# A change to a kernel

A Trainium2 kernel in raw Bass. Each change is traced through the code before it is run; then its result is given, and at the end why.

## The inputs

The reference program's inputs, by name, type and shape:

~~~text
x: float32 [64, 64, 128]
ctx_1024: float32 [64, 64, 128]
mask_BxS2_fk1: float32 [64, 64]
mask_BxS2_ik0: int32 [64, 64]
L0_xattn_Wq: float32 [128, 1024]
L0_xattn_Wk: float32 [128, 1024]
L0_xattn_Wv: float32 [128, 1024]
L0_xattn_Wo: float32 [1024, 128]
L0_ffn_rW1: float32 [128, 512]
L0_ffn_rb1: float32 [512]
L0_ffn_rW2: float32 [512, 512]
L0_ffn_rb2: float32 [512]
L0_ffn_rW3: float32 [512, 8]
L0_ffn_rb3: float32 [8]
L0_ffn_eW1: float32 [8, 128, 512]
L0_ffn_eb1: float32 [8, 512]
L0_ffn_eW2: float32 [8, 512, 128]
L0_ffn_eb2: float32 [8, 128]
L1_xattn_q_w: float32 [128, 128]
L1_xattn_q_b: float32 [128]
L1_xattn_k_w: float32 [128, 128]
L1_xattn_k_b: float32 [128]
L1_xattn_v_w: float32 [128, 128]
L1_xattn_v_b: float32 [128]
L1_ffn_kernel: bfloat16 [128, 128]
L1_ffn_input_scale: float32 [1]
L1_ffn_kernel_scale: float32 [1]
L1_ffn_bias: bfloat16 [128]
L2_xattn_Wq: float32 [128, 128]
L2_xattn_bq: float32 [128]
L2_xattn_Wk: float32 [128, 128]
L2_xattn_bk: float32 [128]
L2_xattn_Wv: float32 [128, 128]
L2_xattn_bv: float32 [128]
L2_xattn_Wo: float32 [128, 128]
L2_xattn_bo: float32 [128]
L2_ffn_router_w: float32 [8, 128]
L2_ffn_w1: float32 [8, 512, 128]
L2_ffn_b1: float32 [8, 512]
L2_ffn_w2: float32 [8, 128, 512]
L2_ffn_b2: float32 [8, 128]
L3_xattn_q_w: float32 [128, 128]
L3_xattn_q_b: float32 [128]
L3_xattn_k_w: float32 [128, 128]
L3_xattn_k_b: float32 [128]
L3_xattn_v_w: float32 [128, 128]
L3_xattn_v_b: float32 [128]
L3_xattn_o_w: float32 [128, 128]
L3_xattn_o_b: float32 [128]
L3_ffn_router_w: float32 [8, 128]
L3_ffn_experts_bias: float32 [8]
L3_ffn_w1: float32 [8, 128, 256]
L3_ffn_w3: float32 [8, 128, 256]
L3_ffn_w2: float32 [8, 256, 128]
L3_ffn_sw1: float32 [1, 128, 256]
L3_ffn_sw3: float32 [1, 128, 256]
L3_ffn_sw2: float32 [1, 256, 128]
~~~

## The kernel

This version passes the check below. Parts that the changes do not touch are left out, as marked.

~~~python
import itertools
from contextlib import ExitStack
import numpy as np
import concourse.bass as bass
from concourse import mybir
F32 = mybir.dt.float32
F32R = mybir.dt.float32r
BF16 = mybir.dt.bfloat16
U32 = mybir.dt.uint32
I32 = mybir.dt.int32
ALU = mybir.AluOpType
ACT = mybir.ActivationFunctionType
AX = mybir.AxisListType.X
P = 128
SEQ = 64
D = 128
TOKENS = 64 * SEQ
TILES = TOKENS // P
HEADS = 16
PAIRS = HEADS // 2
# ... lines 21 to 30 left out
GROUPS = {
    "ident": [("ident", [P, P], F32)],
    "wide_q": [("mask_f_col", [P, TILES], F32), ("wide_wq", [P, 1024], F32)],
# ... lines 34 to 46 stand in the diff
              ("attn3_bk", [P, 1], F32), ("attn3_bv", [P, P], F32), ("attn3_bo", [P, P], F32)],
    "moe_const": [("numbers", [P, EXPERTS], F32), ("earlier", [P, P], F32), ("slot_key", [P, 2 * CAPACITY], F32)],
# ... lines 49 to 62 left out
class Step:
# ... lines 64 to 67 left out
    def at(self, k, c):
        rest = k * self.off + c
        if self.i is None:
            return rest
        by = self.i * (self.stride * k)
        return by + rest if rest >= 0 else by - (-rest)
# ... lines 74 to 78 left out
    def parity(self):
# ... lines 80 to 86 left out
    at = u.at(k, c)
# ... lines 88 to 93 left out
        self.banks = stack.enter_context(nc.psum_tensor("banks", [P, 8 * 512], F32))
        self.bank = [self.banks[:, 512 * n:512 * n + 512] for n in range(8)]
# ... lines 96 to 99 left out
        self.apart, self.half, self.var = (self.sb("norm_" + n, [P, TILES]) for n in ("apart", "half", "var"))
# ... lines 101 to 107 left out
    def sb(self, name, shape, dt=F32, stack=None):
        return (stack or self.stack).enter_context(self.nc.sbuf_tensor(name, shape, dt))
# ... lines 110 to 122 left out
def add_and_norm(core, dve, added, u, y, base):
    x_u = tile_of(core.x, u)
    core.nc.vector.tensor_tensor(x_u, y, base if base is not None else x_u, ALU.add).then_inc(added, 1)
# ... lines 126 to 129 left out
def norm_links(core, dve, tiles):
# ... lines 131 to 133 left out
    mean, rstd, apart, half, var = (v[:, tiles] for v in (core.mean, core.rstd, core.apart, core.half, core.var))
# ... lines 135 to 175 left out
def normalize(core, u, out, rstd, sem, k=1, c=0):
    at = u.at(k, c)
    one = slice(at, at + 1) if isinstance(at, int) else bass.ds(at, 1)
    ins = core.nc.vector.tensor_scalar(out, tile_of(core.x, u, k, c), core.mean[:, one], rstd[:, one],
                                       ALU.subtract, ALU.mult)
    if sem is not None:
        ins.then_inc(sem, 1)
def allocate(core, names, stack=None):
    for group in names:
        core.groups[group] = GROUPS[group]
        core.loaded[group] = core.sem("loaded_" + group)
        core.loads[group] = DMA_INC * len(GROUPS[group])
        for name, shape, dt in GROUPS[group]:
# ... lines 189 to 195 left out
        for name, shape, _ in GROUPS[group]:
# ... lines 197 to 216 left out
        ins = core.nc.vector.bn_stats(core.stats[:, t], core.x[:, t])
# ... lines 218 to 220 left out
def wide_attention(core, later):
    nc, args, w = core.nc, core.args, core.w
    hd = 64
    scale = hd ** -0.5
    GROUP, SLOTS, MASKS, KEPT, LAG = 4, 2, 3, 3, 6
    TOK = GROUP * P
    N_GROUPS = TILES // GROUP
    with ExitStack() as stack:
        sb = lambda name, shape, dt=F32: core.sb("wide_" + name, shape, dt, stack)
# ... lines 230 to 242 left out
        probs_t, heads_t = (w[name][:].rearrange("p (f t) -> p f t", f=PAIRS) for name in ("wide_wq", "wide_wv"))
        probs = [sb("probs0", [P, PAIRS, 2, SEQ])[:], sb("probs1", [P, PAIRS, 2, SEQ])[:], w["wide_wk"][:].rearrange("p (f h k) -> p f h k", f=PAIRS, h=2)]
        top = sb("top", [P, 2, PAIRS])
        total, total_safe = sb("total", [P, PAIRS, 2]), sb("total_safe", [P, PAIRS, 2])
        inverse = sb("inverse", [P, PAIRS, 2])
# ... lines 248 to 258 left out
        ht_taken, made_y, added = sem("ht_taken"), sem("made_y"), sem("added")
# ... lines 260 to 263 left out
        t_bank, y_bank = core.bank[4], core.bank[5]
        half = lambda n: slice(SEQ * n, SEQ * n + SEQ)
# ... lines 266 to 274 left out
        with nc.Block() as block:
# ... lines 276 to 342 left out
            def _(dve):
# ... lines 344 to 392 left out
                for s in range(TILES + LAG):
# ... lines 394 to 442 left out
                    if inside(d) and d % GROUP == GROUP - 1:
# ... lines 444 to 449 left out
                        dve.wait_ge(added, g + 1)
# ... lines 451 to 454 left out
            def _(act):
                arrived(core, act, "wide_q")
                nc.scalar.copy(wq_high[:], w["wide_wq"][:]).then_inc(split_high, 1)
                act.wait_ge(query_ready, 2)
                for s in range(TILES + LAG):
# ... lines 460 to 470 left out
                    if s == 0:
                        arrived(core, act, "wide_k")
                        nc.scalar.copy(wk_high[:], w["wide_wk"][:]).then_inc(split_high, 1)
                    if inside(d):
                        for n in range(2):
# ... lines 476 to 481 left out
                            nc.scalar.copy(heads_t[:, :, half(n)], by_pair(o_bank[n])).then_inc(ht_taken, 1)
                    if inside(e):
# ... lines 484 to 488 left out
                        nc.scalar.copy(probs_t[:, 0:4].rearrange("p f t -> p (f t)"), t_bank[:]).then_inc(pt_taken, 1)
# ... lines 490 to 494 left out
                    if inside(e):
                        act.wait_ge(pt_made, 2 * e + 2)
                        nc.scalar.copy(probs_t[:, 4:8].rearrange("p f t -> p (f t)"), t_bank[:]).then_inc(pt_taken, 1)
                    if inside(p):
                        for n in range(2):
                            act.wait_ge(q_made, 2 * p + 1 + n)
                            nc.scalar.copy(q_t[p % 2][:, n], p_bank[n][:]).then_inc(q_taken, 1)
# ... lines 502 to 506 left out
                    if starts_group(s):
                        act.wait_ge(xt_made, g + 1)
                        nc.scalar.copy(x_high[:], t_bank[:]).then_inc(high_taken, 1)
# ... lines 510 to 514 left out
                        nc.scalar.copy(ctx_high[g % SLOTS][:, TOK:], ctx[g % SLOTS][:, 0:SEQ]).then_inc(ctx_high_ready, 1)
                    if s == TILES - 2:
                        arrived(core, act, "moe0")
                        nc.scalar.copy(core.rw1_high[:], w["moe0_rw1"][:]).then_inc(router_high, 1)
                    if s == TILES + LAG - 1:
                        act.wait_ge(next_turned, 1)
                        nc.scalar.copy(core.x_high[:], t_bank[:]).then_inc(next_high, 1)
                    if s == 1:
                        arrived(core, act, "wide_v")
                        nc.scalar.copy(wv_high[:], w["wide_wv"][:]).then_inc(split_high, 1)
            @block.tensor
            def _(pe):
                arrived(core, pe, "ident")
                for _ in range(WARMING):
                    nc.tensor.matmul(o_bank[1][:, 0:P], w["ident"][:], w["ident"][:], start=True, stop=True)
# ... lines 530 to 557 left out
                for s in range(TILES + LAG):
                    p, b, c, e, d = stages(s)
                    if inside(b):
# ... lines 561 to 565 left out
                        rows, keys = q_t[b % 2], k_t[b % 2]
# ... lines 567 to 599 left out
                    if inside(d):
                        arrived(core, pe, "wide_later")
                        pe.wait_ge(ht_taken, 2 * d + 2)
                        if d % GROUP == 0 and d >= GROUP:
                            pe.wait_ge(added, d // GROUP)
# ... lines 605 to 628 left out
                            ins = nc.tensor.transpose(t_bank[:, t * P:(t + 1) * P], xhat[:, t], w["ident"][:])
                        ins.then_inc(xt_made, 1)
                    if inside(e):
                        pe.wait_ge(pt_taken, 2 * e + 2)
                        pe.wait_ge(v_taken, 4 * (e // 2) + 4)
                        if e >= 1:
                            pe.wait_ge(ht_taken, 2 * e)
                        pe.sem_inc(settled, 1)
                        for t in range(GROUP):
                            for f in range(2):
                                for h2 in range(2):
                                    for n in range(2):
                                        m, rows = 2 * t + f, half(h2 ^ n)
# ... lines 642 to 650 left out
                            ins = nc.tensor.transpose(t_bank[:, t * P:(t + 1) * P], core.xhat[:, t], w["ident"][:])
# ... lines 652 to 658 left out
    at = u.at(2, 0)
    span = slice(at, at + 2) if isinstance(at, int) else bass.ds(at, 2)
    return buffer[:, span, :]
def narrow_attention(core, name, over_keys, masked_keys, later=(), early=True):
    nc, w, args = core.nc, core.w, core.args
    hd = D // HEADS
# ... lines 665 to 670 left out
    with ExitStack() as stack:
        sb = lambda n, shape, dt=F32: core.sb(f"{name}_{n}", shape, dt, stack)
# ... lines 673 to 680 left out
        top = sb("top", [P, 4, 8] if over_keys else [P, 2, 32])
        probs = [sb(f"probs{n}", [P, 2, HEADS, SEQ]) for n in range(2)]
        inverse = sb("inverse", [P, 2 * HEADS])
# ... lines 684 to 690 left out
        if over_keys:
            probs_t = [sb(f"probs_t{n}", [P, PAIRS, P]) for n in range(2)]
            v_bd = [sb(f"v_bd{n}", [P, 2, 2, PAIRS, 2, hd + 1]) for n in range(2)]
            heads = sb("heads", [P, 2, P])
            heads_t = sb("heads_t", [P, 2, P])
        else:
# ... lines 697 to 705 stand in the diff
        last_stats = sem("last_stats")
        norm_ready = sem("norm_ready")
# ... lines 708 to 711 left out
        top_turned, top_taken, lowered = sem("top_turned"), sem("top_taken"), sem("lowered")
        v_made, v_taken = sem("v_made"), sem("v_taken")
        pt_made, pt_taken, headed = sem("pt_made"), sem("pt_taken"), sem("headed")
        halved, summed, inverted, scaled, normed = sem("halved"), sem("summed"), sem("inverted"), sem("scaled"), sem("normed")
        ht_made, ht_taken, made_y = sem("ht_made"), sem("ht_taken"), sem("made_y")
        based_ready, added, duo_stats_made = sem("based_ready"), sem("added"), sem("duo_stats_made")
# ... lines 718 to 726 stand in the diff
        with nc.Block() as block:
            @block.sync
# ... lines 729 to 745 left out
            def _(pool):
                if over_keys:
                    for n in range(2):
                        nc.gpsimd.memset(v_bd[n][:], 0.0).then_inc(zeroed, 1)
# ... lines 750 to 755 left out
                else:
                    for n in range(2):
                        nc.gpsimd.memset(v_bd[n][:], 0.0).then_inc(zeroed, 1)
# ... lines 759 to 761 left out
                def base(u):
                    if u.past(2):
                        pool.wait_ge(added, u.at(1, -1))
# ... lines 765 to 767 left out
                def spread_columns(u):
                    if masked_keys:
                        if u.past(2):
                            pool.wait_ge(scored, u.at(1, -1))
                        nc.gpsimd.tensor_copy(mask_stage[u.parity][:], duo_of(w["minus_huge"], u)).then_inc(mask_staged, 1)
# ... lines 773 to 775 left out
                    shape = [P, 4, 2 * P]
# ... lines 777 to 779 left out
                def add_halves(u):
# ... lines 781 to 783 left out
                    part = probs[u.parity][:, 0]
                    nc.gpsimd.tensor_tensor(halves[:], part[:, :, 0:SEQ // 2], part[:, :, SEQ // 2:SEQ], ALU.add
                                            ).then_inc(halved, 1)
                def scale_values(u):
# ... lines 788 to 803 stand in the diff
                        if p.inside(DUOS):
                            spread_columns(p)
# ... lines 806 to 818 left out
            def _(dve):
                def shifts(tiles):
                    nc.vector.scalar_tensor_tensor(shift[:, tiles], core.mean[:, tiles], -1.0, core.rstd[:, tiles],
                                                   ALU.mult, ALU.mult).then_inc(norm_ready, 1)
# ... lines 823 to 834 stand in the diff
                else:
                    nc.vector.tensor_copy(constant[:], w[name + "_bo"][:]).then_inc(const_ready, 1)
# ... lines 837 to 865 left out
                def take_outputs(f):
                    dve.wait_ge(made_y, f.at(1, 1))
                    dve.wait_ge(based_ready, f.at(1, 1))
                    nc.vector.tensor_tensor(duo_of(core.x, f).rearrange(flat), y_bank[:, 256:512],
                                            based[f.parity][:].rearrange(flat), ALU.add).then_inc(added, 1)
                    duo_stats(f)
                def sums(c):
                    dve.wait_ge(exped, c.at(2, 2))
                    nc.vector.tensor_reduce(total[:, HEADS:2 * HEADS], probs[c.parity][:, 1], AX, ALU.add).then_inc(summed, 1)
                    dve.wait_ge(halved, c.at(1, 1))
# ... lines 876 to 882 stand in the diff
                        dve.wait_ge(pt_made, b.at(4, -4))
                    dve.wait_ge(topped, b.at(1, 1))
                    for t in range(2):
                        scored_part = core.banks[:, 0:4 * 512].rearrange("p (j t g k) -> p t j g k", j=4, t=2, k=SEQ)[:, t]
                        ins = nc.vector.tensor_tensor(
                            probs[b.parity][:, t].rearrange("p (j g) k -> p j g k", j=4), scored_part,
                            top[:].rearrange("p j (t g) -> p t j g", t=2)[:, t].unsqueeze(3).to_broadcast([P, 4, 4, SEQ]),
                            ALU.subtract).then_inc(shifted, 1)
# ... lines 891 to 897 stand in the diff
                def body(s):
                    f, a, c, b, p = stages(s)
# ... lines 900 to 911 left out
                    if f.inside(DUOS):
                        pv = h_bank[:, 0:2 * HEADS * (hd + 1)].rearrange("p (n d) -> p n d", d=hd + 1)
                        dve.wait_ge(headed, f.at(2, 2))
                        nc.vector.reciprocal(inverse[:], pv[:, :, hd]).then_inc(inverted, 1)
                        dve.wait_ge(inverted, f.at(1, 1))
                        nc.vector.tensor_tensor(
                            heads[:].rearrange("p t (h d) -> p (t h) d", d=hd), pv[:, :, 0:hd],
                            inverse[:].unsqueeze(2).to_broadcast([P, 2 * HEADS, hd]), ALU.mult).then_inc(normed, 1)
                        if not projects:
                            dve.wait_ge(normed, f.at(1, 1))
                            dve.wait_ge(based_ready, f.at(1, 1))
                            nc.vector.tensor_tensor(duo_of(core.x, f), heads[:], based[f.parity][:], ALU.add).then_inc(added, 1)
# ... lines 924 to 931 left out
                def duo_stats(f):
                    dve.wait_ge(added, f.at(1, 1))
# ... lines 934 to 941 left out
            def _(act):
                arrived(core, act, name)
                act.wait_ge(norm_ready, 1)
                def normalise(s):
                    if s.past(2):
                        act.wait_ge(xt_made, s.at(1, -1))
                    for t in range(2):
                        at = s.at(2, t)
                        one = slice(at, at + 1) if isinstance(at, int) else bass.ds(at, 1)
                        ins = nc.scalar.activation(xhat[s.parity][:, t], tile_of(core.x, s, 2, t), ACT.Identity,
                                                   bias=shift[:, one], scale=core.rstd[:, one])
                    ins.then_inc(xhat_ready, 1)
# ... lines 954 to 960 stand in the diff
                        act.wait_ge(norm_ready, 2)
                    if f.inside(DUOS) and projects and over_keys:
                        act.wait_ge(ht_made, f.at(1, 1))
                        nc.scalar.copy(heads_t[:].rearrange(flat), h_bank[:, 0:256]).then_inc(ht_taken, 1)
                    if p.inside(DUOS):
                        act.wait_ge(xt_made, p.at(1, 1))
                        nc.scalar.copy(x_t[:], p_bank[:, 0:256]).then_inc(xt_taken, 1)
# ... lines 968 to 986 left out
                    if p.inside(DUOS):
                        nc.scalar.activation(row_t[p.parity][:].rearrange(flat), p_bank[:, 0:256], ACT.Identity,
                                             bias=w[row_b][:, 0:1]).then_inc(qk_taken, 1)
                    if a.inside(DUOS) and not over_keys:
# ... lines 991 to 997 stand in the diff
                            act.wait_ge(headed, b.at(1, -1))
                        for n in range(2):
                            act.wait_ge(lowered, b.at(2, 1 + n))
                            nc.scalar.activation(
                                probs[b.parity][:, :, 8 * n:8 * n + 8].rearrange("p t (j g) k -> p j t (g k)", j=2),
# ... lines 1003 to 1008 left out
                    if b.inside(DUOS):
                        if over_keys:
# ... lines 1011 to 1015 left out
                            for h2 in range(2):
                                rows = slice(SEQ * h2, SEQ * h2 + SEQ)
# ... lines 1018 to 1027 left out
            def _(pe):
                arrived(core, pe, "ident", name)
                if name == "attn3":
                    nc.tensor.matmul(y_of(0), w["attn3_bv"][:], w["attn3_wo"][:], start=True, stop=True).then_inc(const_made, 1)
                arrived(core, pe, "route")
                keep_warm(core, s_bank[3], 10)
                if not over_keys:
                    pe.wait_ge(weighted, 1)
                pe.wait_ge(const_ready, 1)
                half = lambda b: slice(SEQ * b, SEQ * b + SEQ)
                def scores(u):
# ... lines 1039 to 1044 left out
                    for t in range(2):
# ... lines 1046 to 1051 left out
                        for b in range(2):
                            for j, r in enumerate(row_tiles):
                                at = t * P + SEQ * b
                                ins = nc.tensor.matmul(out(j, b), row_t[u.parity][r, t, half(b)], col_bd[r, :, at:at + SEQ],
                                                       start=not masked_keys and (over_keys or t == 0), stop=over_keys,
                                                       skip_group_check=not over_keys)
                    ins.then_inc(scored, 1)
# ... lines 1059 to 1065 stand in the diff
                    pe.wait_ge(top_taken, u.at(2, 1 + n))
                    for b in range(2):
                        for j in range(2 * n, 2 * n + 2):
                            r = slice(32 * j, 32 * j + 32)
                            ins = nc.tensor.matmul(s_bank[j][half(b), :], top_t[r, half(b)], w["row_pick"][r, :],
                                                   start=False, stop=True, skip_group_check=True)
# ... lines 1072 to 1075 left out
                        ins = nc.tensor.transpose(h_bank[:, t * P:(t + 1) * P], heads[:, t], w["ident"][:])
# ... lines 1077 to 1084 left out
                        ins = nc.tensor.transpose(p_bank[:, t * P:(t + 1) * P], xhat[u.parity][:, t], w["ident"][:])
# ... lines 1086 to 1099 left out
                def outputs(u):
                    pe.wait_ge(ht_taken, u.at(1, 1))
                    if over_keys:
                        for t in range(2):
                            ins = nc.tensor.matmul(y_of(t), heads_t[:, t], w[name + "_wo"][:], start=True, stop=True)
                    else:
# ... lines 1106 to 1115 stand in the diff
                    pe.wait_ge(ctx_landed[u.off % 4], u.minus(u.off % 4).at(4, DMA_INC))
                    context = ctx[u.off % 4][:].rearrange(flat)
                    rows, cols = (x_t[:], context) if over_keys else (context, x_t[:])
                    nc.tensor.matmul(p_bank[:, 256:512], w[col_w][:], cols, start=True, stop=True)
                    nc.tensor.matmul(p_bank[:, 0:256], w[row_w][:], rows, start=True, stop=True).then_inc(projected, 1)
# ... lines 1121 to 1138 left out
                def attend(u, t):
                    if t == 0:
                        pe.wait_ge(v_taken, u.at(1, 1))
                        if u.past(1):
                            if projects:
                                pe.wait_ge(added, u.at(1, 0))
                            else:
                                pe.wait_ge(normed, u.at(1, 0))
                    for n in range(2):
                        pe.wait_ge(pt_taken, u.at(4, 2 * t + n + 1))
                        for g in range(4):
                            f = 4 * n + g
                            for b in range(2):
                                at = (t * PAIRS + f) * 2 * (hd + 1)
                                ins = nc.tensor.matmul(h_bank[half(b), at:at + 2 * (hd + 1)], probs_t[t][:, f, half(b)],
                                                       v_bd[u.parity][:, t, b, f].rearrange("p h d -> p (h d)"),
# ... lines 1155 to 1172 stand in the diff
                    if b.inside(DUOS):
                        scores(b)
# ... lines 1175 to 1210 left out
    at = u.at(UNIT, 0)
# ... lines 1212 to 1230 left out
    nc.vector.tensor_copy(core.ident_bf[:], w["ident"][:])
# ... lines 1232 to 1257 left out
def fp8_product(core):
    nc, w = core.nc, core.w
    with ExitStack() as stack:
        sb = lambda n, shape, dt=F32: core.sb("fp8_" + n, shape, dt, stack)
# ... lines 1262 to 1273 left out
        y_summed, added, stats_made = sem("y_summed"), sem("added"), sem("stats_made")
        t_bank, y_bank = core.bank[0:2], core.bank[2:4]
# ... lines 1276 to 1278 left out
        with nc.Block() as block:
            @block.vector
            def _(dve):
# ... lines 1282 to 1315 left out
                def stats(u):
                    dve.wait_ge(added, u + 1)
# ... lines 1318 to 1337 left out
            def _(pool):
                arrived(core, pool, "fp8")
                for u in range(UNITS):
                    pool.wait_ge(y_cast, u + 1)
                    if u >= 2:
                        pool.wait_ge(added, u - 1)
# ... lines 1344 to 1347 left out
                    nc.gpsimd.tensor_tensor(x_of(u), x_of(u), y_biased[u % 2][:], ALU.add).then_inc(added, 1)
            @block.scalar
            def _(act):
# ... lines 1351 to 1372 left out
                def take_turned(u):
# ... lines 1374 to 1376 left out
                    nc.scalar.copy(x_qt[u % 2][:], t_bf[u % 2]).then_inc(xt_taken, 1)
                def cast_unit(u):
# ... lines 1379 to 1381 left out
                    nc.scalar.activation(y_bf[u % 2][:], y_bank[u % 2][:], ACT.Copy, scale=product[:, 0:1]).then_inc(y_cast, 1)
# ... lines 1383 to 1411 left out
def unit_stats(core, dve, added, u):
    dve.wait_ge(added, u.at(1, 1))
    dve.wait_ge(added, 1)
# ... lines 1415 to 1422 left out
STAGED = 8
TO_HIDDEN, TO_OUTPUT = 2, 5
DEEP = 4
ACT_TILES = 5
def sparse_experts(core, name, out=None):
# ... lines 1428 to 1435 left out
    rows = nc.dram_tensor(name + "_rows", (TOKENS, D), F32).ap()
    by_token = lambda ap: ap.rearrange("(p t) c -> p t c", p=P)
    choices = 2 * TILES
    with ExitStack() as stack:
        sb = lambda n, shape, dt=F32: core.sb(f"{name}_{n}", shape, dt, stack)
# ... lines 1441 to 1452 left out
        before = sb("before", [P, 2, (TILES + 1) * EXPERTS], BF16)
# ... lines 1454 to 1490 left out
        known, leaned, weighted = sem("known"), sem("leaned"), sem("weighted")
# ... lines 1492 to 1499 left out
        turn_bank, hid_bank, y_bank = core.bank[0:2], core.bank[2:6], core.bank[6:8]
# ... lines 1501 to 1508 left out
        with nc.Block() as block:
# ... lines 1510 to 1532 left out
            def _(dve):
# ... lines 1534 to 1553 left out
                shape = [P, TILES, EXPERTS]
# ... lines 1555 to 1718 left out
                    nc.tensor.transpose(logits_bank[2 * u // UNITS][:, at:at + P], logits_t[u % 2][:], w["ident"][:]).then_inc(logits_made, 1)
# ... lines 1720 to 1725 left out
                            ins = nc.tensor.transpose(core.bank[u % 2][:, t * P:(t + 1) * P], xhat[u % 4][:, t], w["ident"][:])
# ... lines 1727 to 1763 left out
                        nc.tensor.transpose(turn_bank[b % 2][:, 0:P], x_rows[b % GATHERS][:], w["ident"][:]).then_inc(turned, 1)
# ... lines 1765 to 1784 left out
ROW = P + 4
QUAD = 4
QUADS = TILES // QUAD
SLOT_SPACE = EXPERTS * TOKENS + BLOCKS * P
# ... lines 1789 to 1791 left out
        sb = lambda n, shape, dt=F32: core.sb("moe3_" + n, shape, dt, stack)
# ... lines 1793 to 1832 left out
def attention_into_experts(core, d, out):
    nc, w, args = core.nc, core.w, core.args
    name = "attn3"
    hd = D // HEADS
# ... lines 1837 to 1847 left out
    with ExitStack() as stack:
        sb = lambda n, shape, dt=F32: core.sb(f"{name}_{n}", shape, dt, stack)
# ... lines 1850 to 1861 left out
        top = sb("top", [P, 4, 8])
        probs = [until_back[:, 2048 * n:2048 * n + 2048].rearrange("p (t h k) -> p t h k", t=2, k=SEQ) for n in range(2)]
        inverse = sb("inverse", [P, 2 * HEADS])
# ... lines 1865 to 1867 left out
        v_bd = [sb(f"v_bd{n}", [P, 2, 2, PAIRS, 2, hd + 1]) for n in range(2)]
        heads = sb("heads", [P, 2, P])
        heads_t = sb("heads_t", [P, 2, P])
# ... lines 1871 to 1878 left out
        ht_made, ht_taken, made_y = sem("ht_made"), sem("ht_taken"), sem("made_y")
        based_ready, added, duo_stats_made = sem("based_ready"), sem("added"), sem("duo_stats_made")
# ... lines 1881 to 1886 left out
        s_bank, pt_bank, p_bank, h_bank = core.bank[0:4], core.bank[4:6], core.bank[6], core.bank[7]
        y_of = lambda t: h_bank[:, 256 + t * P:256 + (t + 1) * P]
# ... lines 1889 to 1910 left out
        known, leaned, weighted = signal("known"), signal("leaned"), signal("weighted")
# ... lines 1912 to 1918 left out
        hid_bank, turn_bank, y_bank = core.bank[0:4], core.bank[4:6], core.bank[6:8]
# ... lines 1920 to 1925 left out
        with nc.Block() as block:
# ... lines 1927 to 2006 left out
            def _(dve):
                scales, picks = [0], [0]
                def scaled(ins):
# ... lines 2010 to 2016 left out
                def norm_part(g, part):
# ... lines 2018 to 2020 left out
                    mean, rstd, apart, half, var = (v[:, tiles] for v in (core.mean, core.rstd, core.apart, core.half, core.var))
# ... lines 2022 to 2148 left out
                nc.vector.tensor_scalar(group_bias[:], w["group_mask"][:], w["attn3_bk"][:, 0:1], None, ALU.mult).then_inc(biased, 1)
# ... lines 2150 to 2355 left out
            def _(act):
# ... lines 2357 to 2379 left out
                for s in range(STEPS_ALL):
# ... lines 2381 to 2419 left out
                    if inside(b):
# ... lines 2421 to 2425 left out
                        for h2 in range(2):
                            rows = slice(SEQ * h2, SEQ * h2 + SEQ)
# ... lines 2428 to 2472 left out
            def _(pe):
# ... lines 2474 to 2477 left out
                half = lambda b: slice(SEQ * b, SEQ * b + SEQ)
# ... lines 2479 to 2492 left out
                        ins = nc.tensor.transpose(h_bank[:, t * P:(t + 1) * P], heads[:, t], w["ident"][:])
# ... lines 2494 to 2501 left out
                        ins = nc.tensor.transpose(p_bank[:, t * P:(t + 1) * P], xhat[u % 2][:, t], w["ident"][:])
# ... lines 2503 to 2520 left out
                        ins = nc.tensor.matmul(y_of(t), heads_t[:, t], w["attn3_wo"][:], start=True, stop=True)
# ... lines 2522 to 2555 left out
                        ins = nc.tensor.transpose(pt_bank[1][:, at + t * P:at + t * P + P], d.xhat[:, 2 * u + t, 0:P], w["ident"][:])
# ... lines 2557 to 2573 left out
                def to_hidden(m):
                    routed, b = item(m)
                    if routed:
                        pe.wait_ge(turn_taken, b + 1)
                        pe.wait_ge(staged_w, b + 1)
                        weights, rhs = staged[b % STAGED][:], xb_t[b % DEEP][:]
                    else:
                        weights, rhs = w["moe3_pack"][:, 0], d.x_t[:, b // UNIT, b % UNIT * P:(b % UNIT + 1) * P]
# ... lines 2582 to 2587 left out
                def to_output(m):
                    routed, b = item(m)
                    weights = staged[b % STAGED][:] if routed else w["moe3_pack"][:, 0]
# ... lines 2591 to 2601 left out
                        ins = nc.tensor.matmul(spell_bank[0:1, k * P:(k + 1) * P], place_of[:, k:k + 1], w["ident"][:], start=True, stop=True)
# ... lines 2603 to 2681 left out
                        nc.tensor.transpose(turn_bank[b % 2][:, 0:P], x_rows[b % LOADS][:, 0:P], w["ident"][:]).then_inc(turned, 1)
# ... lines 2683 to 2690 left out
        self.ring, self.at = ring, {}
# ... lines 2692 to 2714 left out
    def add(self, name, key, count, first=0):
# ... lines 2716 to 2723 left out
SLOTS = 2 * CAPACITY
# ... lines 2725 to 2732 left out
def capacity_experts(core):
# ... lines 2734 to 2736 left out
    half = half_e * SLOTS
    ucols = UNIT * SLOTS
    with ExitStack() as stack:
        sb = lambda n, shape, dt=F32: core.sb(f"moe0_{n}", shape, dt, stack)
# ... lines 2741 to 2775 left out
        with nc.Block() as block:
# ... lines 2777 to 2915 left out
            def _(act):
# ... lines 2917 to 2931 left out
                def rows(name, u, out):
                    for g in range(2):
                        bank = bank_of(name, u, g)
                        nc.scalar.copy(out[g][0:half, :], bank[0:half, :]).then_inc(taken[uses.bank(name, u, g)], 1)
# ... lines 2936 to 2944 left out
                for s in range(STEPS):
# ... lines 2946 to 2951 left out
                    if s + 1 < UNITS:
                        act.wait_ge(transposed, s + 1)
                        nc.scalar.copy(x_high[:], t_bank[:]).then_inc(high_taken, 1)
# ... lines 2955 to 2985 left out
            def _(pe):
# ... lines 2987 to 3023 left out
                def rows(name, u, source):
# ... lines 3025 to 3035 left out
                        ins = nc.tensor.transpose(t_bank[:, t * P:t * P + P], xhat[u % 3][:, t], w["ident"][:])
# ... lines 3037 to 3063 left out
                for s in range(STEPS):
# ... lines 3065 to 3093 left out
                        nc.tensor.matmul(small[:, 0:UNIT * EXPERTS], w["earlier"][:], chosen[:].rearrange("p t e -> p (t e)"),
                                         start=True, stop=True).then_inc(placed, 1)
# ... lines 3096 to 3115 left out
                    if c in range(UNITS):
                        bank = bank_of("final", c, 0)
                        for g in range(2):
                            wait_taken("weights", c, g)
                            wait_taken("output", c, g)
                        for t in range(UNIT):
                            at = slice(t * P, t * P + P)
                            for g in range(2):
                                ins = nc.tensor.matmul(bank[:, at], w_rows[g][:, at], y_rows[g][:, at], start=(g == 0), stop=(g == 1))
                        ins.then_inc(made_of("final", c, 0), 1)
# ... lines 3126 to 3134 stand in the diff
    return weights.reshape(weights.shape[0], -1, P, weights.shape[-1]).transpose(2, 0, 1, 3)
def program(nc, args, out):
    with ExitStack() as stack:
        core = Core(nc, stack, args)
        small = ["const", "attn1", "moe_const", "route", "dispatch", "fp8", "attn2", "attn3"]
        allocate(core, ["ident"] + small)
        core.rows, core.cleared = nc.dram_tensor("moe3_rows", (SLOT_SPACE, ROW), F32).ap(), core.sem("moe3_cleared")
# ... lines 3142 to 3156 left out
        core.results2 = nc.dram_tensor("moe2_results", (FILLED * P, D), F32).ap()
        core.slot2, core.weight2 = core.sb("moe2_slot", [P, 2, TILES], U32), core.sb("moe2_weight", [P, 2, TILES])
# ... lines 3159 to 3171 left out
def kernel(**inputs):
# ... lines 3173 to 3175 left out
    laid = {}
    laid["x"] = a["x"].reshape(TOKENS, D)
    laid["ident"] = np.eye(P, dtype=np.float32)
    laid["ctx_t"] = a["ctx_1024"].reshape(TILES, P, D).transpose(2, 0, 1)
    mask_f = a["mask_BxS2_fk1"]
    laid["mask_f_rows"] = mask_f.reshape(TILES // 2, 2 * P)
    laid["mask_f_col"] = mask_f.reshape(TILES, P).T
# ... lines 3183 to 3191 stand in the diff
    laid["batch_rows"] = np.zeros((P, P), np.float32)
    for j in range(4):
        laid["mask_i_rows"][32 * j:32 * j + 2] = a["mask_BxS2_ik0"].reshape(TILES, 2, SEQ).transpose(1, 0, 2)
        laid["batch_rows"][32 * j:32 * j + 2] = np.arange(2)[:, None] == halves
    by_half = lambda v: v.reshape(D, PAIRS, 2, 8).transpose(0, 2, 1, 3).reshape(D, P)
    for n, (wq, wk, wv) in {
        1: (a["L1_xattn_q_w"].T, a["L1_xattn_k_w"].T, by_half(a["L1_xattn_v_w"].T)),
        2: (a["L2_xattn_Wq"], a["L2_xattn_Wk"], a["L2_xattn_Wv"]),
# ... lines 3200 to 3206 stand in the diff
    laid["attn1_bo"] = row(a["L1_xattn_v_b"])
    laid["attn2_bq"], laid["attn2_bk"] = column(a["L2_xattn_bq"]), column(a["L2_xattn_bk"])
# ... lines 3209 to 3214 left out
    earlier = (token[:, None] // SEQ == token[None, :] // SEQ) & (token[:, None] < token[None, :])
# ... lines 3216 to 3271 left out
~~~

## The check

Each version is built for the chip and then run in the instruction-level simulator with its race detector on. The run must end, and the outputs must be finite and agree with the reference within bounds. A version can fail by a data race, a semaphore race, a deadlock, NaN or inf, wrong values, a read of memory that it has not written, or a refusal by the build. The simulator fills memory that was never written with NaN and refuses most reads of bytes that still belong to an earlier tile. The race detector takes semaphore waits and drains, with what follows from them, as order. Queue order serves between TensorE's matmuls and transposes, except in the row-tile case below; on another engine it does not order a compute instruction's write after an earlier compute instruction's read, whatever the distance. It also counts as data races, when nothing orders them, two engines on one PSUM bank and 32-partition quadrant, reads included; two matmuls from different row tiles of one tiling mode into one bank and quadrant; and two Pool instructions in which different Q7 cores both read or both write the same 16 partitions, the cores being counted from each operand's start partition. A wait on an engine's compute instruction covers its earlier compute instructions. Most reads of SBUF or PSUM bytes last written under another tensor's name are refused, padding included.

## Change 1, to the kernel above

~~~diff
--- before.py
+++ after.py
@@ -34,13 +34,13 @@
     "wide_k": [("wide_wk", [P, 1024], F32)],
     "wide_v": [("wide_wv", [P, 1024], F32)],
     "wide_later": [("wide_wo", [P, 8, P], F32)],
-    "const": [("group_mask", [P, 4], F32), ("block_mask", [P, 2], F32), ("row_pick", [P, 512], F32)],
+    "const": [("group_mask", [P, 4], F32), ("row_pick", [P, 512], F32)],
     "mask_i": [("mask_i_rows", [P, TILES, SEQ], I32), ("batch_rows", [P, P], F32)],
     "attn1": [("attn1_wq", [P, P], F32), ("attn1_wk", [P, P], F32), ("attn1_wv", [P, P], F32),
               ("attn1_bq", [P, 1], F32), ("attn1_bk", [P, 1], F32),
               ("attn1_bo", [P, P], F32)],
     "attn2": [("attn2_wq", [P, P], F32), ("attn2_wk", [P, P], F32), ("attn2_wv", [P, P], F32),
-              ("attn2_wo", [P, 2, P], F32), ("attn2_bq", [P, 1], F32), ("attn2_bk", [P, 1], F32),
+              ("attn2_wo", [P, P], F32), ("attn2_bq", [P, 1], F32), ("attn2_bk", [P, 1], F32),
               ("attn2_bv", [P, P], F32), ("attn2_bo", [P, P], F32)],
     "attn3": [("attn3_wq", [P, P], F32), ("attn3_wk", [P, P], F32), ("attn3_wv", [P, P], F32),
               ("attn3_wo", [P, P], F32), ("attn3_bq", [P, 1], F32),
@@ -697,9 +697,8 @@
             halves = sb("halves", [P, HEADS, SEQ // 2])
             total = sb("total", [P, 2 * HEADS])
             v_biased = [sb(f"v_biased{n}", [P, 2, P]) for n in range(2)]
-            v_bd = [sb(f"v_bd{n}", [P, 2, PAIRS, 2, 2, 2, hd]) for n in range(2)]
+            v_bd = [sb(f"v_bd{n}", [P, 2, 4, 4, 4, hd]) for n in range(2)]
             heads_t = sb("heads_t", [P, 2, 2, SEQ])
-            rows_w = sb("rows_w", [P, 2, 2, P])
             top_t = sb("top_t", [P, P])
         ctx_landed = [sem(f"ctx_landed{n}") for n in range(4)]
         zeroed, weighted, const_made, const_ready = sem("zeroed"), sem("weighted"), sem("const_made"), sem("const_ready")
@@ -718,9 +717,10 @@
         s_bank = core.bank[0:4]
         pt_bank = core.bank[4:6]
         p_bank = core.bank[6]
-        h_bank = core.bank[7] if over_keys else core.bank[4]
+        h_bank = core.bank[7] if over_keys else None
+        h_half = [core.bank[4], core.bank[7]]
         y_bank = core.bank[7]
-        top_bank = [core.bank[5], core.bank[7]]
+        top_bank = core.bank[5]
         y_of = lambda t: y_bank[:, 256 + t * P:256 + (t + 1) * P]
         row_w, col_w = (name + "_wq", name + "_wk") if over_keys else (name + "_wk", name + "_wq")
         row_b, col_b = (name + "_bq", name + "_bk") if over_keys else (name + "_bk", name + "_bq")
@@ -788,16 +788,12 @@
                     pool.wait_ge(inverted, u.at(1, 1))
                     if u.past(2):
                         pool.wait_ge(headed, u.at(1, -1))
-                    for b in range(2):
-                        rows = slice(SEQ * b, SEQ * b + SEQ)
-                        if b == 1:
-                            pool.wait_ge(scaled, u.at(2, 1))
-                        own = v_bd[u.parity][rows].rearrange("p t f x b h d -> p (t f) (x b h) d")[:, :, 2 * b:2 * b + 6:5]
-                        nc.gpsimd.tensor_tensor(
-                            own, v_biased[u.parity][rows].rearrange("p t (f h d) -> p (t f) h d", h=2, d=hd),
-                            inverse[rows].rearrange("p (f h) -> p f h", h=2).unsqueeze(3)
-                            .to_broadcast([SEQ, 2 * PAIRS, 2, hd]), ALU.mult).then_inc(scaled, 1)
-                    pool.wait_ge(scaled, u.at(2, 2))
+                    own = v_bd[u.parity][:].rearrange("p t j q a d -> p (t j) (q a) d")[:, :, 0:16:5]
+                    nc.gpsimd.tensor_tensor(
+                        own, v_biased[u.parity][:].rearrange("p t (j q d) -> p (t j) q d", q=4, d=hd),
+                        inverse[:].rearrange("p (n q) -> p n q", q=4).unsqueeze(3).to_broadcast([P, 8, 4, hd]), ALU.mult
+                    ).then_inc(scaled, 1)
+                    pool.wait_ge(scaled, u.at(1, 1))
                 def body(s):
                     f, a, c, b, p = stages(s)
                     if over_keys:
@@ -823,12 +819,7 @@
                 shifts(FIRST_HALF)
                 arrived(core, dve, "const", name)
                 if not over_keys:
-                    nc.vector.memset(top[:], 0.0)
-                    for g in range(2):
-                        for b in range(2):
-                            ins = nc.vector.tensor_scalar(rows_w[:, g, b], w[name + "_wo"][:, g],
-                                                          w["block_mask"][:, b:b + 1], None, ALU.mult)
-                    ins.then_inc(weighted, 1)
+                    nc.vector.memset(top[:], 0.0).then_inc(weighted, 1)
                 if name == "attn3":
                     dve.wait_ge(const_made, 1)
                     nc.vector.tensor_tensor(constant[:], y_of(0), w["attn3_bo"][:], ALU.add).then_inc(const_ready, 1)
@@ -876,7 +867,7 @@
                     nc.vector.tensor_reduce(total[:, 0:HEADS], halves[:], AX, ALU.add).then_inc(summed, 1)
                     dve.wait_ge(summed, c.at(2, 2))
                     if c.past(1):
-                        dve.wait_ge(scaled, c.at(2, 0))
+                        dve.wait_ge(scaled, c.at(1, 0))
                     nc.vector.reciprocal(inverse[:], total[:]).then_inc(inverted, 1)
                 def shift_down(b):
                     if b.past(2):
@@ -891,7 +882,7 @@
                 def bias_values(b):
                     dve.wait_ge(v_made, b.at(1, 1))
                     if b.past(2):
-                        dve.wait_ge(scaled, b.at(2, -2))
+                        dve.wait_ge(scaled, b.at(1, -1))
                     nc.vector.tensor_tensor(
                         v_biased[b.parity][:], p_bank[:, 0:256].rearrange("p (t c) -> p t c", t=2),
                         w[name + "_bv"][:].unsqueeze(1).to_broadcast([P, 2, P]), ALU.add).then_inc(v_taken, 1)
@@ -954,7 +945,7 @@
                 def take_top(b, n):
                     rows = slice(64 * n, 64 * n + 64)
                     act.wait_ge(top_turned, b.at(2, 1 + n))
-                    nc.scalar.copy(top_t[rows], top_bank[n][rows, 0:P]).then_inc(top_taken, 1)
+                    nc.scalar.copy(top_t[rows], top_bank[rows, 0:P]).then_inc(top_taken, 1)
                 def body(s):
                     f, a, c, b, p = stages(s)
                     if s.off == DUOS // 2:
@@ -991,7 +982,9 @@
                         act.wait_ge(headed, a.at(1, 1))
                         if a.past(1):
                             act.wait_ge(made_y, a.at(1, 0))
-                        nc.scalar.copy(heads_t[:].rearrange("p t g q -> p (t g q)"), h_bank[:, 0:4 * SEQ]).then_inc(ht_taken, 1)
+                        for b2 in range(2):
+                            ins = nc.scalar.copy(heads_t[:, :, b2], h_half[b2][:, 0:P].rearrange("p (t q) -> p t q", t=2))
+                        ins.then_inc(ht_taken, 1)
                     if b.inside(DUOS) and not over_keys:
                         take_top(b, 1)
                         if b.past(2):
@@ -1059,7 +1052,7 @@
                 def turn_top(u, n):
                     pe.wait_ge(topped, u.at(2, 1 + n))
                     for j in range(2 * n, 2 * n + 2):
-                        ins = nc.tensor.matmul(top_bank[n][32 * j:32 * j + 32, 0:P], top[:, n], w["ident"][:],
+                        ins = nc.tensor.matmul(top_bank[32 * j:32 * j + 32, 0:P], top[:, n], w["ident"][:],
                                                start=True, stop=True)
                     ins.then_inc(top_turned, 1)
                 def lower(u, n):
@@ -1106,10 +1099,8 @@
                         if u.past(1):
                             pe.wait_ge(added, u.at(1, 0))
                         for t in range(2):
-                            for g in range(2):
-                                for b in range(2):
-                                    ins = nc.tensor.matmul(y_bank[half(b), 256 + t * P:256 + (t + 1) * P],
-                                                           heads_t[:, t, g], rows_w[:, g, b], start=(g == 0), stop=(g == 1))
+                            ins = nc.tensor.matmul(y_of(t), heads_t[:, t].rearrange("p b q -> p (b q)"), w[name + "_wo"][:],
+                                                   start=True, stop=True)
                     ins.then_inc(made_y, 1)
                 def project(u):
                     pe.wait_ge(xt_taken, u.at(1, 1))
@@ -1155,18 +1146,18 @@
                                                        start=True, stop=True)
                     ins.then_inc(headed, 1)
                 def attend_over_queries(u):
-                    pe.wait_ge(scaled, u.at(2, 2))
+                    pe.wait_ge(scaled, u.at(1, 1))
                     if u.past(1):
                         pe.wait_ge(ht_taken, u.at(1, 0))
+                        pe.wait_ge(added, u.at(1, 0))
                     for t in range(2):
-                        for g in range(2):
-                            for x in range(2):
-                                for j in range(4):
-                                    f = 4 * g + j
+                        for q in range(4):
+                            for j in range(4):
+                                for b in range(2):
                                     ins = nc.tensor.matmul(
-                                        h_bank[32 * j:32 * j + 32, (2 * t + g) * SEQ:(2 * t + g + 1) * SEQ],
-                                        v_bd[u.parity][:, t, f, x].rearrange("p b h d -> p (b h d)"),
-                                        probs[u.parity][:, t, 2 * f + x], start=(x == 0), stop=(x == 1))
+                                        h_half[b][32 * j:32 * j + 32, t * SEQ:(t + 1) * SEQ],
+                                        v_bd[u.parity][half(b), t, j, q].rearrange("p a d -> p (a d)"),
+                                        probs[u.parity][half(b), t, 4 * j + q], start=(q == 0), stop=(q == 3))
                     ins.then_inc(headed, 1)
                 def body(s):
                     f, a, c, b, p = stages(s)
@@ -3126,9 +3117,6 @@
 def by_query(mask):
     rows = mask.reshape(TILES, 2, 1, SEQ).transpose(1, 2, 0, 3)
     return np.broadcast_to(rows, (2, SEQ, TILES, SEQ)).reshape(P, TILES, SEQ)
-def twice_rows(weights):
-    rows = weights.reshape(2, 4, 1, 16, -1).transpose(1, 2, 3, 0, 4)
-    return np.broadcast_to(rows, (4, 2, 16, 2, rows.shape[-1])).reshape(P, 2, -1)
 def by_group(weights):
     return weights.reshape(-1, P, weights.shape[-1]).transpose(1, 0, 2)
 def outputs_of(weights):
@@ -3183,9 +3171,8 @@
     laid["mask_f_keys"] = by_query(mask_f)
     laid["wide_wq"], laid["wide_wk"], laid["wide_wv"] = a["L0_xattn_Wq"], a["L0_xattn_Wk"], a["L0_xattn_Wv"].reshape(D, PAIRS, 2, 64).transpose(0, 2, 1, 3).reshape(D, 1024)
     laid["wide_wo"] = a["L0_xattn_Wo"].reshape(8, P, D).transpose(1, 0, 2)
-    heads, halves, batches = np.arange(P) // 8, np.arange(P) // SEQ, np.arange(P) // 16 % 2
+    heads, halves = np.arange(P) // 8, np.arange(P) // SEQ
     laid["group_mask"] = (heads[:, None] % 4 == np.arange(4)).astype(np.float32)
-    laid["block_mask"] = (batches[:, None] == np.arange(2)).astype(np.float32)
     group_row = 8 * (np.arange(P) // 32 % 2) - np.arange(P) % 32
     laid["row_pick"] = np.repeat(group_row[:, None] + np.arange(8) == 0, SEQ, axis=1).astype(np.float32)
     laid["mask_i_rows"] = np.zeros((P, TILES, SEQ), a["mask_BxS2_ik0"].dtype)
@@ -3200,7 +3187,7 @@
         3: (a["L3_xattn_q_w"].T, a["L3_xattn_k_w"].T, by_half(a["L3_xattn_v_w"].T)),
     }.items():
         laid[f"attn{n}_wq"], laid[f"attn{n}_wk"], laid[f"attn{n}_wv"] = wq, wk, wv
-    laid["attn2_wo"], laid["attn3_wo"] = twice_rows(a["L2_xattn_Wo"]), a["L3_xattn_o_w"].T
+    laid["attn2_wo"], laid["attn3_wo"] = a["L2_xattn_Wo"], a["L3_xattn_o_w"].T
     column = lambda v: v.reshape(-1, P).T
     row = lambda v: np.broadcast_to(v[None, :], (P, v.shape[0]))
     laid["attn1_bq"], laid["attn1_bk"] = column(a["L1_xattn_q_b"]), column(a["L1_xattn_k_b"])
~~~

### Trace

**Step 1. The hunks in order.**
- GROUPS: `block_mask` leaves "const"; `attn2_wo` becomes [P, P].
- Allocation: `v_bd` becomes [P, 2, 4, 4, 4, hd]; `rows_w` goes.
- Banks: `h_bank` becomes None over queries, `h_half` is banks 4 and 7, `top_bank` is bank 5 alone.
- Pool `scale_values`: one instruction over 128 partitions, one `scaled` per duo instead of two.
- DVE start: the weight masking goes; the memset of `top` increments `weighted`.
- DVE `sums`, `bias_values`: `scaled` counts halve.
- ACT: `take_top` reads bank 5; the heads copy becomes two copies, one per bank.
- PE: `turn_top`, `outputs` and `attend_over_queries` rewritten, with a new wait on `added`.
- Host: `twice_rows`, `batches` and `block_mask` go; `attn2_wo` is laid out plain.

**Step 2. Const and weights.** Does PE still see `row_pick` and `attn2_wo` loaded? `arrived(core, dve, "const", name)` precedes the memset, and PE takes `pe.wait_ge(weighted, 1)`, so `row_pick` is covered. `attn2_wo` belongs to group attn2, which PE awaits with `arrived(core, pe, "ident", name)`. Load counts use `len(GROUPS[group])`, so removing a member adjusts them. The memset reaches later DVE writes of `top` through weighted, PE scores and `scored`. Other uses of `block_mask` or `twice_rows` could only lie in unprinted lines; none is printed.

**Step 3. Pool operands.** `v_bd` strides in elements are t 512, j 128, q 32, a 8, d 1. Merging (t j) gives 8 at 128; (q a) gives 16 at 8. The slice 0:16:5 picks 0, 5, 10, 15, that is q = a, shape [P, 8, 4, 8]. `v_biased` has t 128, j 32, q 8, which merges to [P, 8, 4, 8] too. `inverse` [P, 32] gives n = 4t + j and q, so it indexes 16t + (4j + q). All operands are SBUF, starting at partition 0, so core k serves 16k..16k+15 throughout. The off-diagonal blocks keep the zeros of the whole-buffer memset, which writes the same size as before: 1024 floats.

**Step 4. `scaled` counts.** Duo 0 brings it to 1, duo 1 to 2, duo u to u+1. PE and Pool wait for u+1. `sums(c)` waits for c before rewriting `inverse`, so duo c-1's reader is done. `bias_values(b)` waits for b-1, meaning duo b-2, which used the same parity of `v_biased`. Pool's reuse of `v_bd` waits `headed` ≥ u-1, meaning duo u-2. At u=2 that is 1, at u=31 it is 30. The counts agree on every printed use.

**Step 5. Attend, values.** For t, j, b the stationary operand is `v_bd[half(b), t, j, q]`, [64, 32], and the moving one is `probs[half(b), t, 4j+q]`, [64, 64]. Both start at partition 0 or 64, and the output starts at 32j, as the tile rules want. Summing q = 0..3 leaves row 32j + 8a + d holding head 4j + a, dimension d, which is the natural column order of `attn2_wo`. The old code paired head 2f + x the same way.

**Step 6. Attend, accumulation bits.** Does one group's `start` spoil another? The Trainium skill's PSUM page says the clear covers the bank times the written quadrants. Open groups at one time differ in j (quadrant) or b (bank). For t=0, q=3 ends before t=1, q=0 starts, and clearing leaves data intact. The same clear in bank 7 touches only bits of y columns 256..511, whose groups start and stop in one matmul. No partial sum is lost.

**Step 7. Row tiles.** b=0 uses rows 0–63 and b=1 rows 64–127, two row tiles of one tiling mode, between which queue order would not serve in one bank and quadrant. They write banks 4 and 7 respectively, so they never meet in one bank and quadrant. Within one b the row tile is the same, so the accumulation order holds. Against `outputs` in bank 7, `ht_taken` and `added` waits separate the two, so row-tile order is not needed.

**Step 8. Heads and outputs.** ACT writes `heads_t[:, :, b2]`, [P, 2, 64], from columns t*64+q of each bank; the increment on the second copy covers the first. `heads_t[:, t]` flattens to columns b*64+q, 128 tokens, so `y_of(t)` is [128, 128] in token order. The copies come after `made_y` ≥ a, so `heads_t` is free.

**Step 9. Bank 7, three engines.** Can DVE's read of y(a-1) meet PE's attend(a) or ACT's copy of duo a? Attend(a) waits `added` ≥ a, and ACT waits for `headed`, which follows it. Outputs(a) waits `ht_taken` ≥ a+1, so ACT's read is over before PE writes y(a). For duo 0 no earlier y exists. This pairing closes through `pe.wait_ge(added, u.at(1, 0))`.

**Step 10. Bank 5.** `turn_top(u, 0)` writes partitions 0–63 and `turn_top(u, 1)` writes 64–127. ACT reading one half while PE writes the other is on different quadrants, which the PSUM page allows. The next `turn_top(u+1, n)` follows `lower(u, n)`, whose `top_taken` wait shows the half was copied. `heads` is allocated only in the over_keys branch, and the printed `h_bank` uses need over_keys names or sit in its helpers, so None is not indexed there.

**Step 11. Can the new `added` wait hang?** Attend(a) needs take_outputs(a-1), hence outputs(a-1) issued earlier on PE. ACT copies heads(a) only after `made_y` ≥ a, and only then runs `take_top(b, 1)`, for which `lower(b, 1)` waits. So outputs(a-1) is issued no later than that step, before `lower(b, 1)`. If it stood after attend(a) in the body, PE would block itself; if before, it needs `ht_taken` from the earlier duo and an `added` count that attend(a-1) has already waited for. The rest of the PE body is left out, as is the place of take_outputs in the DVE body. In the old code DVE's read of y also had to be ordered against ACT's and PE's bank 7 top work, which fits an early take_outputs, but that does not settle the matter.

**Step 12. Forecast.** Values, counts, quadrants and operand rules all close. The riskiest new access is attend's write into bank 7 beside y, closed by the wait on `added`. The remaining risk is a deadlock from that wait if the unprinted PE order puts outputs after attend; nothing printed shows this. A pass is expected.

Verdict before the run: it passes the check (chance of passing: 75 in 100).

### Result

The version passed the check. It also gave the right result on a Trainium2 chip.

## Why change 1 passed

A near version failed with a data race:

~~~text
PsumBankConflict: PSUM bank conflict (core 0): DVE READ(banks) and the earlier PE WRITE(banks) both use PSUM bank 7, partitions 0-31, and nothing orders them: the earlier instruction is PE instruction #7500 and engine DVE is only synchronized with PE instructions through #7482.
Prior Instruction I-15112 :  PE Matmult out=[dt.float32@banks_set+3584:[[4096, 32], [1, 64]]] in=[dt.float32@attn2_probs0_set+131200:[[2048, 64], [1, 64]], dt.float32@attn2_v_bd0_set+65600:[[1024, 64], [1, 32]]] start_tensor_calc=False stop_tensor_calc=False tile_size=(64, 32) tile_position=(64, 0) 
[cut]
~~~

From that version to this one:

~~~diff
--- before.py
+++ after.py
@@ -1150,4 +1150,5 @@
                     if u.past(1):
                         pe.wait_ge(ht_taken, u.at(1, 0))
+                        pe.wait_ge(added, u.at(1, 0))
                     for t in range(2):
                         for q in range(4):
~~~

The place that could most easily have broken is PSUM bank 7. `h_half = [core.bank[4], core.bank[7]]` puts the second batch's head values in columns 0 to 127 there, while `y_bank` keeps its products in columns 256 to 511. Disjoint columns do not help: by the Trainium skill's PSUM page and the stated check, two engines on one bank and quadrant must be ordered, reads included.

The added `pe.wait_ge(added, u.at(1, 0))` orders them. Attend of duo u waits until DVE has read y of duo u-1 in `take_outputs`, which increments `added`. In the other direction, `outputs(u)` waits for `ht_taken`, so ACT's copies are over before y is written.

The near version lacks only that wait. Its message names a PE matmul at column 3584 = 7 * 512, tile position (64, 0), `v_bd` offset 65600 = 64 * 1024 + 64: t = 0, j = 0, q = 2, b = 1 of `attend_over_queries`, in bank 7, partitions 0-31. The DVE read is not named; it is likely `y_bank[:, 256:512]` in `take_outputs`, whose `made_y` wait covers PE only through the earlier `outputs`. In the kernel before the change the heads over queries were in bank 4, so `attend_over_queries` never wrote bank 7.

The trace in hindsight. Step 9 decided it: it paired attend with DVE's read of y and closed on `pe.wait_ge(added, u.at(1, 0))`, the very line the near version lacks. Two details are false. Step 4 says "at u=31 it is 30"; there are 4096 / 128 = 32 tiles and a duo spans two, so 16 duos, the last being u = 15, where the wait wants 14. Step 5 says "column order of `attn2_wo`"; the product contracts over the partitions of `attn2_wo`, so its row order is meant. Both conclusions stand. Step 11 rested on left-out lines, the order of calls in the PE and DVE bodies; the pass settles its doubt, as the new wait does not hang.

To carry over. When a change places a second product into a PSUM bank that another engine still reads, check for a wait from that reader before the new write, even where the columns are disjoint.
